# A change to a kernel

A Trainium2 kernel in Tile. Each change is traced through the code before it is run; then its result is given, and at the end why.

## The inputs

From the reference program:

~~~python
kernel_name = 'mk_gnn_preln_d1_gnn_r8_3a1a56'
_drawn_inputs = setup_inputs
def setup_inputs(seed: int=0):
    np.random.seed(seed)
    _w = jnp.asarray
    def _rec_inputs():
        import jax
        import jax.numpy as jnp
        _gk = jax.random.key(seed)
        x = -0.0009044 + 1 * jax.random.normal(jax.random.fold_in(_gk, 1), (12500, 32), jnp.float32)
        src = jax.random.randint(jax.random.fold_in(_gk, 2), (400000,), 0, 12500, jnp.int32)
        dst = jax.random.randint(jax.random.fold_in(_gk, 3), (400000,), 0, 12500, jnp.int32)
        _o = jnp.argsort(dst, stable=True)
        src = src[_o]
        dst = dst[_o]
        edge_attr_32 = 0.000196303 + 1.00016 * jax.random.normal(jax.random.fold_in(_gk, 11), (400000, 32), jnp.float32)
        return (x, src, dst, edge_attr_32)
    x, src, dst, edge_attr_32 = _rec_inputs()
    def _L0_gnn_setup():
        import jax, jax.numpy as jnp
        import numpy as np
        N_NODES = 6250
        N_EDGES = 100000
        X_DIM = 32
        E_DIM = 32
        HID = 64
        OUT = 32
        key = jax.random.key(seed)
        ks = jax.random.split(key, 6)
        x = jax.random.normal(ks[0], (N_NODES, X_DIM), dtype=jnp.float32)
        edge_index = jax.random.randint(ks[1], (2, N_EDGES), 0, N_NODES, dtype=jnp.int64)
        edge_attr = jax.random.normal(ks[2], (N_EDGES, E_DIM), dtype=jnp.float32)
        in_dim = 2 * X_DIM + E_DIM
        W1 = jax.random.normal(ks[3], (in_dim, HID), dtype=jnp.float32) * (1.0 / np.sqrt(in_dim))
        b1 = jnp.zeros((HID,), dtype=jnp.float32)
        W2 = jax.random.normal(ks[4], (HID, OUT), dtype=jnp.float32) * (1.0 / np.sqrt(HID))
        b2 = jnp.zeros((OUT,), dtype=jnp.float32)
        return {'x': x, 'edge_index': edge_index, 'edge_attr': edge_attr, 'W1': W1, 'b1': b1, 'W2': W2, 'b2': b2}
    _L0_gnn_all = _L0_gnn_setup()
    _L0_gnn_in = {k: v for k, v in _L0_gnn_all.items() if k in ('W1', 'b1', 'W2', 'b2')}
    del _L0_gnn_all
    return {'x': x, 'src': src, 'dst': dst, 'edge_attr_32': edge_attr_32, 'L0_gnn_W1': _L0_gnn_in['W1'], 'L0_gnn_b1': _L0_gnn_in['b1'], 'L0_gnn_W2': _L0_gnn_in['W2'], 'L0_gnn_b2': _L0_gnn_in['b2']}
def setup_inputs(seed=0):
    import zlib
    import numpy as np
    out = dict(_drawn_inputs(seed))
    spreads = {'L0_gnn_b1': (0.0, 0.1), 'L0_gnn_b2': (0.0, 0.1)}
    factors = {}
    for name, (base, spread) in spreads.items():
        noise = np.random.default_rng([zlib.crc32(name.encode()), seed]).standard_normal(out[name].shape)
        drawn = base * np.exp(spread * noise) if base else spread * noise
        out[name] = jnp.asarray(drawn.astype(out[name].dtype))
    for name, factor in factors.items():
        out[name] = (out[name] * factor).astype(out[name].dtype)
    return out
~~~

## The kernel

This version passes the check below.

~~~python
from contextlib import ExitStack
import concourse.bass as bass
import concourse.tile as tile
from concourse import mybir
from concourse.masks import make_identity
from concourse._compat import with_exitstack
F32 = mybir.dt.float32
F32R = mybir.dt.float32r
F16 = mybir.dt.float16
BF16 = mybir.dt.bfloat16
I32 = mybir.dt.int32
AF = mybir.ActivationFunctionType
ALU = mybir.AluOpType
AX = mybir.AxisListType
DRAM = bass.MemoryType.DRAM
PSUM = bass.MemoryType.PSUM
SP = mybir.EngineType.SP
PE = mybir.EngineType.PE
DVE = mybir.EngineType.DVE
ACT = mybir.EngineType.Activation
P = 128
N = 12500
E = 400000
D = 32
HID = 64
NT = 98
NP = P * NT
NS = 4
W = 32
C = 512
J = C // P
K = C // D
NCH = 196
S = NCH * C
SE = E // NS
TS = S // P
EP = NS * S
KEYS = 4
LOAD = 4
A1 = 7
A0 = NT // A1
MM = 4
MMC = range(NCH - 1)
SOME = 3
AHEAD = 4
BLOCK = 14
NB = NCH // BLOCK
FIRST = 16
PIECE = 2 * A0
GP = 3
ROUND = 12582912.0
LOW = 1e30
BY_ACT = range(A1 - 2, A1)
ZERO = 392
WEIGHTS = 6 * HID + D + P + 1
EPS = 1e-5
def ap(t, offset, dims):
    return bass.AP(tensor=t.tensor, offset=t.offset + offset, ap=dims)
@with_exitstack
def gnn_kernel(ctx, tc, x, src, src_mm, src_t, dst, dst_ext, lo, lo_c, ends_b, edge_attr, weights, w1, w2, b2, out):
    nc = tc.nc
    const = ctx.enter_context(tc.tile_pool(name="const", bufs=1))
    dram = ctx.enter_context(tc.tile_pool(name="dram", bufs=1, space=DRAM))
    gathered = ctx.enter_context(tc.tile_pool(name="gathered", bufs=24))
    h_d = dram.tile([NP, D], F32, name="h_d")
    q_d = dram.tile([NP, HID], F32, name="q_d")
    pen_d = dram.tile([EP], BF16, name="pen_d")
    top_d = [dram.tile([NP, D], F32, name=f"top_d{k}") for k in range(2)]
    key_d = dram.tile([len(MMC) * MM * P], F16, name="key_d")
    acc_d = dram.tile([NP, D], F32, name="acc_d")
    v_d = dram.tile([P, D], F32, name="v_d")
    xs = const.tile([P, NT, D], F32, name="xs")
    x_v = x.rearrange("(p t) f -> p t f", p=P)
    h_v = h_d.rearrange("(p t) f -> p t f", p=P)
    pieces = [slice(k, min(k + PIECE, NT)) for k in range(0, NT, PIECE)]
    nc.scalar.dma_start(xs[:, pieces[GP]], x_v[:, pieces[GP]])
    for k in range(GP):
        (nc.sync, nc.scalar)[k % 2].dma_start(xs[:, pieces[k]], x_v[:, pieces[k]])
    src_i = const.tile([P, NCH, K], I32, name="src_i")
    nc.sync.dma_start(src_i.rearrange("p c t -> p (c t)"), src)
    lo_i = const.tile([1, NCH, NS], I32, name="lo_i")
    nc.sync.dma_start(lo_i, lo_c.rearrange("(o c) s -> o c s", o=1))
    ident = const.tile([P, P], F32, name="ident")
    make_identity(nc, ident)
    counts = const.tile([P, W + A1 + A0], F32, name="counts")
    nc.gpsimd.iota(counts[:, :W], pattern=[[1, W]], base=1, channel_multiplier=0,
                   allow_small_or_imprecise_dtypes=True)
    nc.gpsimd.iota(counts[:, W:W + A1], pattern=[[1, A1]], base=0, channel_multiplier=A1,
                   allow_small_or_imprecise_dtypes=True)
    nc.gpsimd.iota(counts[:, W + A1:], pattern=[[1, A0]], base=0, channel_multiplier=0,
                   allow_small_or_imprecise_dtypes=True)
    below = const.tile([P, NCH], F32, name="below")
    for s in range(NS):
        nc.gpsimd.iota(below[s * W:(s + 1) * W], pattern=[[0, NCH]], base=0, channel_multiplier=-1,
                       allow_small_or_imprecise_dtypes=True)
    key_n = const.tile([P, A1], F32, name="key_n")
    nc.gpsimd.iota(key_n, pattern=[[-1, A1]], base=0, channel_multiplier=-A1,
                   allow_small_or_imprecise_dtypes=True)
    hs = const.tile([P, 2, A1, D, A0], F32R, name="hs")
    place_k = const.tile([P, len(MMC) * MM], F32, name="place_k")
    wt = const.tile([P, WEIGHTS], F32, name="wt")
    nc.scalar.dma_start(wt, weights)
    wq = wt[:, 0:4 * HID]
    w1a = wt[:, 4 * HID:5 * HID]
    w1c = wt[:, 5 * HID:6 * HID]
    w2x = wt[:, 6 * HID:6 * HID + D]
    b2r = wt[:, 6 * HID + D:6 * HID + D + P]
    b1c = wt[:, 6 * HID + D + P:WEIGHTS]
    ones = const.tile([P, 1], F32, name="ones")
    nc.gpsimd.memset(ones, 1.0)
    bad = const.tile([P, NB + 1, 2], F32, name="bad")
    nc.gpsimd.memset(bad[:, NB], 0.0)
    general_i = const.tile([1, 1], I32, name="general_i")
    def gather(c):
        n = min(K - MM * (c in MMC), (SE - c * C) // D)
        parts = []
        for k in range(0, n, SOME):
            parts.append(gathered.tile([P, SOME, D], F32, name="gh"))
            for i in range(min(SOME, n - k)):
                nc.gpsimd.indirect_dma_start(
                    out=parts[-1][:, i, :], out_offset=None, in_=h_d[:, :],
                    in_offset=bass.IndirectOffsetOnAxis(ap=src_i[:, c, k + i:k + i + 1], axis=0))
        return parts
    early = ctx.enter_context(tc.tile_pool(name="early", bufs=2))
    early_ps = ctx.enter_context(tc.tile_pool(name="early_ps", bufs=1, space=PSUM))
    ctx.enter_context(tc.manual_schedule(engines={SP, PE, DVE, ACT}))
    consts = early_ps.tile([P, C], F32, name="consts")[:, :W + A1 + A0]
    count_ps, key_ps, place_ps = consts[:, :W], consts[:, W:W + A1], consts[:, W + A1:]
    nc.vector.tensor_copy(consts, counts)
    keys = {}
    hots = {}
    masks = {}
    mm_rows = {}
    gh = {}
    hts = {}
    loaded_b, ats = {}, {}
    def group(out, of, last=None):
        nc.vector.tensor_scalar(out, of, 1.0 / A0, 0.5 / A0 - 0.5, op0=ALU.mult, op1=ALU.add)
        nc.vector.tensor_scalar(out, out, ROUND, None, op0=ALU.add)
        nc.vector.tensor_scalar(out if last is None else last, out, ROUND, None, op0=ALU.subtract)
    def places(start, stop):
        se = src_i[:, MMC.start + start:MMC.start + stop, K - MM:]
        pk = place_k.rearrange("p (c m) -> p c m", m=MM)[:, start:stop]
        group(pk, se)
        nc.vector.scalar_tensor_tensor(pk, pk, -float(A0), se, op0=ALU.mult, op1=ALU.add)
    def load_keys(c, queue=nc.scalar):
        if c in MMC and c % KEYS == 0:
            n = min(KEYS, MMC.stop - c)
            kb = early.tile([P, KEYS, MM * P], F16, name="kb", bufs=2)
            queue.dma_start(kb[:, :n], ap(key_d, (c - MMC.start) * MM * P,
                                           [[0, P], [MM * P, n], [1, MM * P]]))
            for k in range(n):
                keys[c + k] = kb[:, k]
    def hot_of(c):
        if c not in hots:
            hots[c] = early.tile([P, A1, MM * P], F32R, name="hot", bufs=2)
        return hots[c]
    def one_hots(c, start, stop):
        if c not in MMC:
            return
        n = stop - start
        nc.vector.tensor_tensor(hot_of(c)[:, start:stop], keys[c][:, None, :].to_broadcast([P, n, MM * P]),
                                key_ps[:, start:stop, None].to_broadcast([P, n, MM * P]), op=ALU.is_equal)
    def one_hots_act(c, groups=BY_ACT):
        if c not in MMC:
            return
        for k in groups:
            away = early.tile([P, MM * P], F32, name="away", bufs=2)
            nc.scalar.activation(away, keys[c], AF.Square, bias=key_n[:, k:k + 1])
            nc.scalar.activation(hot_of(c)[:, k], away, AF.Relu, bias=ones, scale=-1.0)
    def mask_of(c):
        if c in MMC:
            masks[c] = early.tile([P, MM, A0], F32, name="mask", bufs=2)
            nc.vector.tensor_tensor(
                masks[c], place_ps[:, None, :].to_broadcast([P, MM, A0]),
                place_k[:, (c - MMC.start) * MM:(c - MMC.start + 1) * MM, None].to_broadcast([P, MM, A0]),
                op=ALU.is_equal)
    def tile(c, m):
        if c not in MMC:
            return
        if m == 0:
            mm_rows[c] = early.tile([P, MM, D], F32, name="gm", bufs=6)
        hot = hots[c]
        e = slice(m * P, (m + 1) * P)
        po = early_ps.tile([P, C], F32, name="pv", bufs=3)[:, :D * A0]
        for k in range(A1):
            for part in range(2):
                nc.tensor.matmul(po, hot[:, k, e], hs[:, part, k].rearrange("p f a -> p (f a)"),
                                 start=(k == 0 and part == 0), stop=(k == A1 - 1 and part == 1))
        of_group = po.rearrange("p (f a) -> p f a", a=A0)
        one = early.tile([P, D, A0], F32, name="one", bufs=2)
        nc.vector.tensor_tensor(one, of_group, masks[c][:, m, None, :].to_broadcast([P, D, A0]), op=ALU.mult)
        nc.vector.tensor_reduce(mm_rows[c][:, m, :], one, axis=AX.X, op=ALU.max)
    def to_features(c, part):
        if c >= NCH:
            return
        if c not in hts:
            hts[c] = early.tile([P, K, D], F32, name="ht", bufs=4)
        ht = hts[c]
        n = min(K - MM * (c in MMC), (SE - c * C) // D)
        if part < J:
            r = slice(part * SOME, min((part + 1) * SOME, n))
            if r.start < n:
                nc.vector.transpose(ht[:, r].rearrange("p k e -> p (k e)"),
                                    gh[c][part][:, :r.stop - r.start].rearrange("p k f -> p (k f)"))
        elif c in MMC:
            nc.vector.transpose(ht[:, n:].rearrange("p k e -> p (k e)"),
                                mm_rows.pop(c).rearrange("p k f -> p (k f)"))
        elif n < K:
            nc.vector.memset(ht[:, n:], 0.0)
    def load_block(b, queue=nc.scalar):
        edges = early.tile([P, 2, NS * BLOCK, J], I32, name="di")
        queue.dma_start(edges, dst[:, b])
        ends = early.tile([P, 2, NS * BLOCK], I32, name="ends")
        queue.dma_start(ends, ap(ends_b, b * 2 * NS * BLOCK, [[0, P], [NS * BLOCK, 2], [1, NS * BLOCK]]))
        loaded_b[b] = edges[:, 0], edges[:, 1], ends[:, 0], ends[:, 1]
    def make_block(b):
        di, dn, lo_b, hi_b = loaded_b.pop(b)
        at = ats[b] = early.tile([P, NS * BLOCK, J], F32, name="at")
        step = early.tile([P, NS * BLOCK, J], F32, name="step", bufs=1)
        wide = early.tile([P, NS * BLOCK], F32, name="wide", bufs=1)
        nc.vector.tensor_tensor(at, di, lo_b[:, :, None].to_broadcast([P, NS * BLOCK, J]), op=ALU.subtract)
        nc.vector.tensor_tensor(step, di, dn, op=ALU.is_gt)
        nc.vector.tensor_reduce(bad[:, b, 0:1], step, axis=AX.XY, op=ALU.max)
        nc.vector.tensor_tensor(step, di, dn, op=ALU.not_equal)
        nc.vector.scalar_tensor_tensor(at, at, 1.0, step, op0=ALU.add, op1=ALU.mult)
        nc.vector.tensor_tensor(wide, hi_b, lo_b, op=ALU.subtract)
        nc.vector.tensor_reduce(bad[:, b, 1:2], wide, axis=AX.X, op=ALU.max)
    again = src_i.rearrange("p c t -> p (c t)").bitcast(F32).rearrange("p (t f) -> p t f", f=D)
    with tc.tile_pool(name="nodes", bufs=1) as pool, tc.tile_pool(name="nodes_ps", bufs=2, space=PSUM) as ps:
        sp = pool.tile([P, len(MMC) * MM], I32, name="sp")
        nc.scalar.dma_start(sp, src_mm)
        load_block(0, nc.sync)
        zero = early.tile([P, ZERO], F32, name="zero", bufs=1)
        nc.gpsimd.memset(zero, 0.0)
        h = pool.tile([P, NT, D], F32, name="h")
        sq = pool.tile([P, NT, D], F32, name="sq")
        eps = pool.tile([P, 1], F32, name="eps")
        nc.gpsimd.memset(eps, EPS)
        half = pool.tile([P, pieces[GP].stop - pieces[GP].start, D // 2], F32, name="half")
        lo_w = pool.tile([P, NCH], I32, name="lo_w")
        nc.scalar.dma_start(lo_w, ap(lo, 0, [[NCH, NS], [0, W], [1, NCH]]))
        shares = [(nc.gpsimd if k == GP else nc.vector, pool.tile([P, 2, PIECE], F32, name=f"st{k}"), r)
                  for k, r in enumerate(pieces)]
        def total(v, out, of):
            if v is nc.vector:
                v.tensor_reduce(out, of, axis=AX.X, op=ALU.add)
                return
            k = D // 2
            v.tensor_tensor(half, of[:, :, :k], of[:, :, k:], op=ALU.add)
            while k > 2:
                k //= 2
                v.tensor_tensor(half[:, :, :k], half[:, :, :k], half[:, :, k:2 * k], op=ALU.add)
            v.tensor_tensor(out[:, :, None], half[:, :, 0:1], half[:, :, 1:2], op=ALU.add)
        for k in (0, 1, GP, 2):
            v, st, r = shares[k]
            n = r.stop - r.start
            total(v, st[:, 0, :n], xs[:, r])
            mean = st[:, 0, :n, None].to_broadcast([P, n, D])
            if v is nc.vector:
                v.scalar_tensor_tensor(h[:, r], mean, -1.0 / D, xs[:, r], op0=ALU.mult, op1=ALU.add)
            else:
                v.tensor_scalar(st[:, 0, :n], st[:, 0, :n], 1.0 / D, None, op0=ALU.mult)
                v.tensor_tensor(h[:, r], xs[:, r], mean, op=ALU.subtract)
            nc.scalar.activation(sq[:, r], h[:, r], AF.Square)
        for v, st, r in shares:
            n = r.stop - r.start
            total(v, st[:, 1, :n], sq[:, r])
            nc.scalar.activation(st[:, 0, :n], st[:, 1, :n], AF.Sqrt, scale=1.0 / D, bias=eps)
        for v, st, r in shares:
            n = r.stop - r.start
            nc.vector.reciprocal(st[:, 1, :n], st[:, 0, :n])
            factor = st[:, 1, :n, None].to_broadcast([P, n, D])
            nc.vector.scalar_tensor_tensor(h[:, r], h[:, r], 0.0, factor, op0=ALU.max, op1=ALU.mult)
            nc.sync.dma_start(h_v[:, r], h[:, r])
        for c in range(2):
            gh[c] = gather(c)
        q_v = q_d.rearrange("(p t) o -> p t o", p=P)
        steps = [[(k, min(4, NT - k)) for k in range(t, min(t + 16, NT), 4)] for t in range(0, NT, 16)]
        hts_q = []
        def q_transpose(i):
            fours = steps[i]
            rows = fours[0][1] * D
            hp = ps.tile([P, 4, P], F32, name="hp")
            for j, (k, n) in enumerate(fours):
                nc.tensor.transpose(hp[:n * D, j], h[:, k:k + n].rearrange("p t f -> p (t f)"), ident)
            hts_q.append(pool.tile([P, 4, P], F32, name="hq", bufs=2))
            nc.vector.tensor_copy(hts_q[i][:rows, :len(fours)], hp[:rows, :len(fours)])
        def q_multiply(i):
            fours = steps[i]
            qs = pool.tile([P, 16, HID], F32, name="qs", bufs=4)
            for j in range(0, len(fours), 2):
                two = fours[j:j + 2]
                pp = ps.tile([P, 8, HID], F32, name="pp", bufs=2)
                for m, (k, n) in enumerate(two):
                    nc.tensor.matmul(pp[:, 4 * m:4 * m + n].rearrange("p t o -> p (t o)"), hts_q[i][:n * D, j + m],
                                     wq[:n * D, :n * HID], start=True, stop=True)
                k, n = two[0][0] - fours[0][0], sum(n for _, n in two)
                nc.scalar.activation(qs[:, k:k + n], pp[:, :n], AF.Copy)
            k, n = fours[0][0], sum(n for _, n in fours)
            nc.sync.dma_start(q_v[:, k:k + n], qs[:, :n])
        def parts_of(k):
            r = pieces[k]
            g = slice(r.start // A0, r.stop // A0)
            return [h[:, r].rearrange("p (g a) f -> p g a f", a=A0)] + \
                [hs[:, part, g].rearrange("p g f a -> p g a f") for part in range(2)]
        def split_1(k):
            hr, h1, _ = parts_of(k)
            nc.scalar.activation(h1, hr, AF.Copy)
        def split_2(k):
            hr, h1, h2 = parts_of(k)
            nc.vector.tensor_tensor(h2, hr, h1, op=ALU.subtract)
        for k in range(2):
            split_1(k)
            q_transpose(k)
        key = pool.tile([P, len(MMC) * MM], F32, name="key")
        key16 = pool.tile([P, len(MMC) * MM], F16, name="key16")
        group(key, sp, key16)
        nc.sync.dma_start(key_d.rearrange("(p e) -> p e", p=P), key16)
        load_keys(0, nc.sync)
        de = pool.tile([P, EP // P + 1], I32, name="de")
        nc.sync.dma_start(de, ap(dst_ext, 0, [[EP // P, P], [1, EP // P + 1]]))
        for i in range(len(steps)):
            q_multiply(i)
            if i + 2 < len(steps):
                q_transpose(i + 2)
            if i < len(pieces):
                split_2(i)
                if i + 2 < len(pieces):
                    split_1(i + 2)
        one_hots(0, 0, BY_ACT.start)
        one_hots_act(0)
        places(0, FIRST)
        mask_of(0)
        nc.vector.tensor_tensor(below, below, lo_w, op=ALU.subtract)
        pen = pool.tile([P, EP // P], BF16, name="pen")
        for k in range(0, EP // P, EP // P // 4):
            r = slice(k, k + EP // P // 4)
            nc.vector.tensor_tensor(pen[:, r], de[:, k + 1:k + 1 + EP // P // 4], de[:, r], op=ALU.not_equal)
            nc.scalar.activation(pen[:, r], pen[:, r], AF.Copy, scale=-LOW)
        nc.sync.dma_start(pen_d.rearrange("(p e) -> p e", p=P), pen)
        tile(0, 0)
        to_features(0, 0)
        one_hots_act(1, range(3, A1))
        one_hots(1, 0, 3)
        mask_of(1)
        for m in range(1, MM):
            tile(0, m)
            to_features(0, m)
        to_features(0, J)
    ea_v = edge_attr.rearrange("s f e -> (s f) e")
    with tc.tile_pool(name="edges", bufs=3) as pool, tc.tile_pool(name="edges_ps", bufs=1, space=PSUM) as ps:
        loaded = {}
        windows = {}
        ofs = {}
        bases = {}
        def load(c, queue=nc.scalar):
            if c % LOAD == 0:
                n = min(LOAD, NCH - c) * C
                ea = pool.tile([P, LOAD * C], F32, name="ea", bufs=2)
                nc.sync.dma_start(ea[:, :n], ea_v[:, c * C:c * C + n])
                db = pool.tile([P, LOAD * C], I32, name="db", bufs=2)
                pb = pool.tile([P, LOAD * C], BF16, name="pb", bufs=2)
                queue.dma_start(db[:, :n], ap(dst_ext, 1 + c * C, [[S, NS], [0, D], [1, n]]))
                queue.dma_start(pb[:, :n], ap(pen_d, c * C, [[S, NS], [0, D], [1, n]]))
                for k in range(c, min(c + LOAD, NCH)):
                    loaded[k] = [t[:, (k - c) * C:(k - c + 1) * C] for t in (ea, db, pb)]
            if c % 2 == 0:
                _, base = nc.values_load_multi_w_load_instructions(
                    lo_i[0:1, c:c + 2], engines=[SP], min_val=0, max_val=N,
                    skip_runtime_bounds_check_because="dst is a node, or N where the host pads")
                for k in range(2):
                    bases[c + k] = base[k * NS:(k + 1) * NS]
            qw = pool.tile([P, HID], F32, name="qw", bufs=8)
            for s in range(NS):
                nc.sync.dma_start(qw[s * W:(s + 1) * W, :], q_d[bass.ds(bases[c][s], W), :])
            windows[c] = qw, bases.pop(c)
        def window_hots(c):
            of = ofs[c] = pool.tile([P, C], F32, name="of", bufs=3)
            nc.scalar.activation(of, loaded[c][1], AF.Square, bias=below[:, c:c + 1])
            nc.scalar.activation(of, of, AF.Relu, bias=ones, scale=-1.0)
        def lasts(c):
            last = pool.tile([P, J, NS, W], F32, name="last", bufs=2)
            at = ats[c // BLOCK].rearrange("p (s c) j -> p s c j", s=NS)[:, :, c % BLOCK].rearrange("p s j -> p j s")
            nc.vector.tensor_tensor(last, count_ps[:, None, None, :].to_broadcast([P, J, NS, W]),
                                    at[:, :, :, None].to_broadcast([P, J, NS, W]), op=ALU.is_equal)
            return last
        def leave_1(c, sm):
            px = early_ps.tile([P, C], F32, name="pv", bufs=3).rearrange("p (j q) -> p j q", j=J)
            for j in range(J):
                nc.tensor.transpose(px[:, j, :], sm[:, j * P:(j + 1) * P], ident)
            so = pool.tile([P, J, P], F32, name="so", bufs=2)
            nc.vector.tensor_tensor(so, px, b2r[:, None, :].to_broadcast([P, J, P]), op=ALU.add)
            return so
        def leave_2(c, so, last):
            pw = early_ps.tile([P, C], F32, name="pv", bufs=3)[:, :2 * D]
            for j in range(J):
                for g in range(2):
                    nc.tensor.matmul(pw[g * 2 * W:(g + 1) * 2 * W],
                                     last[:, j, 2 * g:2 * g + 2].rearrange("p s w -> p (s w)"),
                                     so[:, j, g * 2 * D:(g + 1) * 2 * D], start=(j == 0), stop=(j == J - 1))
            wo = pool.tile([P, 2 * D], F32, name="wo")
            nc.scalar.activation(wo, pw, AF.Copy)
            _, base = windows.pop(c)
            for s in range(NS):
                g = slice(s * W, (s + 1) * W)
                nc.sync.dma_start(top_d[s % 2][bass.ds(base[s], W), :], wo[g, s % 2 * D:(s % 2 + 1) * D])
        def into_ph(ph, pairs, start, stop):
            for s in range(NS):
                g = slice(s * D, (s + 1) * D)
                for x, (w, e) in enumerate(pairs):
                    nc.tensor.matmul(ph[s][x * HID:(x + 1) * HID], w[g], e[g], start=start, stop=stop)
        def edges_into(c):
            if c < NCH:
                ph = [ps.tile([P, C], F32, name=f"ph{s}") for s in range(NS)]
                into_ph(ph, [(w1c, loaded[c + x][0]) for x in range(2)], True, False)
                return ph
        def windows_into(c, ph):
            if c < NCH:
                into_ph(ph, [(windows[c + x][0], ofs.pop(c + x)) for x in range(2)], False, False)
        for c in range(AHEAD):
            load(c, nc.sync)
        make_block(0)
        for c in range(2):
            window_hots(c)
        one_hots_act(2)
        for m in range(MM):
            tile(1, m)
            to_features(1, m)
            if m < 2:
                one_hots(2, *((0, 2), (2, BY_ACT.start))[m])
        to_features(1, J)
        for t in top_d:
            nc.scalar.dma_start(ap(t, 0, [[NT * D, P], [ZERO, NT * D // ZERO], [1, ZERO]]),
                                zero[:, None, :].to_broadcast([P, NT * D // ZERO, ZERO]))
        mask_of(2)
        ph = edges_into(0)
        windows_into(0, ph)
        sm = None
        leave = lambda: None
        for c in range(0, NCH, 2):
            a, b = c + 2, c + 3
            for k in range(a, min(a + 2, NCH)):
                gh[k] = gather(k)
            load_keys(a + 2)
            for k in range(c + AHEAD, min(c + AHEAD + 2, NCH)):
                load(k)
            b_next = (c + 3 * AHEAD) // BLOCK
            if c % LOAD and b_next < NB and b_next not in ats and b_next not in loaded_b:
                load_block(b_next)
            if a == NCH - 2:
                nc.gpsimd.tensor_tensor(again.rearrange("p (g a) f -> p g a f", a=A0),
                                        hs[:, 0].rearrange("p g f a -> p g a f"),
                                        hs[:, 1].rearrange("p g f a -> p g a f"), op=ALU.add)
            tile(a, 0)
            to_features(a, 0)
            ht = [hts.pop(c + x).rearrange("p k e -> p (k e)") for x in range(2)]
            into_ph(ph, [(w1a, ht[x]) for x in range(2)], False, True)
            hid = []
            for s in range(NS):
                hid.append(pool.tile([P, C], F32, name="hid", bufs=6))
                nc.scalar.activation(hid[s], ph[s], AF.Relu, bias=b1c)
            for k in range(a, min(a + 2, NCH)):
                window_hots(k)
            one_hots_act(b)
            one_hots(b, 0, 2)
            tile(a, 1)
            to_features(a, 1)
            one_hots(b, 2, BY_ACT.start)
            mask_of(b)
            tile(a, 2)
            to_features(a, 2)
            last = [lasts(c)]
            ph = edges_into(a)
            pv = [early_ps.tile([P, C], F32, name="pv", bufs=3) for x in range(2)]
            for s in range(NS):
                for x in range(2):
                    g = slice(x * HID, (x + 1) * HID)
                    nc.tensor.matmul(pv[x][s * D:(s + 1) * D], w2x[g], hid[s][g], start=True, stop=True)
            windows_into(a, ph)
            leave()
            sms = []
            for x in range(2):
                before = -LOW if sm is None else sm[:, C - 1:C]
                sm = pool.tile([P, C], F32, name="sm", bufs=3)
                nc.vector.tensor_tensor_scan(sm, loaded.pop(c + x)[2], pv[x], before, op0=ALU.add, op1=ALU.max)
                sms.append(sm)
            tile(a, 3)
            one_hots_act(a + 2)
            to_features(a, 3)
            to_features(a, J)
            so = leave_1(c, sms[0])
            last.append(lasts(c + 1))
            tile(b, 0)
            to_features(b, 0)
            one_hots(a + 2, 0, 2)
            leave_2(c, so, last[0])
            tile(b, 1)
            to_features(b, 1)
            so = leave_1(c + 1, sms[1])
            one_hots(a + 2, 2, BY_ACT.start)
            mask_of(a + 2)
            tile(b, 2)
            to_features(b, 2)
            if c == 2 * AHEAD:
                places(FIRST, len(MMC))
            if (c + 4) % BLOCK == 0 and (c + 4) // BLOCK < NB:
                make_block((c + 4) // BLOCK)
            tile(b, 3)
            to_features(b, 3)
            to_features(b, J)
            if c == (NB - 1) * BLOCK:
                nc.vector.tensor_scalar(bad[:, :NB, 1], bad[:, :NB, 1], float(W), None, op0=ALU.is_ge)
                nc.vector.tensor_tensor(bad[0:1, NB], lo_i[:, NCH - 1, :2], lo_i[:, 0, 2:], op=ALU.subtract)
                nc.vector.tensor_scalar(bad[0:1, NB], bad[0:1, NB], float(-W), None, op0=ALU.is_gt)
                worst = pool.tile([P, 1], F32, name="worst", bufs=1)
                nc.vector.tensor_reduce(worst, bad, axis=AX.XY, op=ALU.max)
                bp = early_ps.tile([P, C], F32, name="pv", bufs=3)[0:1, 0:1]
                nc.tensor.matmul(bp, worst, ones, start=True, stop=True)
                nc.vector.tensor_copy(general_i, bp)
            leave = lambda c=c + 1, so=so, last=last[1]: leave_2(c, so, last)
        leave()
    with tc.tile_pool(name="out", bufs=1) as pool:
        acc = pool.tile([P, NT, D], F32, name="acc")
        part = pool.tile([P, NT, D], F32, name="part")
        top_v = [t.rearrange("(p t) f -> p t f", p=P) for t in top_d]
        flag = nc.values_load(general_i[0:1, 0:1], min_val=0, max_val=P)
        with tc.If(flag > 0):
            with tc.tile_pool(name="general", bufs=1) as gp, tc.tile_pool(name="general_ps", bufs=1, space=PSUM) as ps:
                acc_v = acc_d.rearrange("(p t) f -> p (t f)", p=P)
                nc.vector.memset(acc, 0.0)
                nc.sync.dma_start(acc_v, acc.rearrange("p t f -> p (t f)"))
                lower = gp.tile([P, P], F32, name="lower")
                nc.gpsimd.iota(lower, pattern=[[-1, P]], base=0, channel_multiplier=1,
                               allow_small_or_imprecise_dtypes=True)
                nc.vector.tensor_scalar(lower, lower, 0.0, None, op0=ALU.is_gt)
                w1f = gp.tile([3 * D, HID], F32, name="w1f")
                nc.sync.dma_start(w1f, w1)
                w2f = gp.tile([HID + 1, D], F32, name="w2f")
                nc.sync.dma_start(w2f[:HID], w2)
                nc.sync.dma_start(w2f[HID:], b2[None, :])
                hid = gp.tile([HID + 1, P], F32, name="hid1")
                nc.vector.memset(hid[HID:], 1.0)
                dst_t = dst_ext[1:1 + EP].rearrange("(s t p) -> s t p", s=NS, p=P)
                ea_t = edge_attr.rearrange("s f (t p) -> s t f p", p=P)
                with tc.For_i(0, TS, 1) as i:
                    for s in range(NS):
                        d_ap = dst_t[s, bass.ds(i, 1), :]
                        dc = gp.tile([P, 1], I32, name="dc")
                        dr = gp.tile([P, P], I32, name="dr")
                        sc = gp.tile([P, 1], I32, name="sc")
                        nc.sync.dma_start(dc, d_ap.rearrange("o p -> p o"))
                        nc.sync.dma_start(dr, d_ap.to_broadcast([P, P]))
                        nc.sync.dma_start(sc, src_t[s, bass.ds(i, 1), :].rearrange("o p -> p o"))
                        xg = gp.tile([P, 2 * D], F32, name="xg")
                        for k, idx in ((0, sc), (1, dc)):
                            nc.gpsimd.indirect_dma_start(
                                out=xg[:, k * D:(k + 1) * D], out_offset=None, in_=h_d[:, :],
                                in_offset=bass.IndirectOffsetOnAxis(ap=idx[:, :1], axis=0))
                        xt = gp.tile([3 * D, P], F32, name="xt")
                        nc.sync.dma_start(xt[2 * D:], ea_t[s, bass.ds(i, 1)].rearrange("o f p -> (o f) p"))
                        pg = ps.tile([2 * D, P], F32, name="pg")
                        nc.tensor.transpose(pg, xg, ident)
                        nc.vector.tensor_copy(xt[:2 * D], pg)
                        p1 = ps.tile([HID, P], F32, name="p1")
                        nc.tensor.matmul(p1, w1f, xt, start=True, stop=True)
                        nc.scalar.activation(hid[:HID], p1, AF.Relu, bias=b1c[:HID])
                        p2 = ps.tile([P, D], F32, name="p2")
                        nc.tensor.matmul(p2, hid, w2f, start=True, stop=True)
                        ve = gp.tile([P, D], F32, name="ve")
                        nc.vector.tensor_copy(ve, p2)
                        nc.sync.dma_start(v_d, ve)
                        sb = gp.tile([P, P, D], F32, name="sb")
                        nc.sync.dma_start(sb, v_d[None, :, :].to_broadcast([P, P, D]))
                        dcf = gp.tile([P, 1], F32, name="dcf")
                        nc.vector.tensor_copy(dcf, dc)
                        eq = gp.tile([P, P], F32, name="eq")
                        nc.vector.tensor_scalar(eq, dr, dcf, None, op0=ALU.is_equal)
                        nc.vector.tensor_tensor(sb, sb, eq[:, :, None].to_broadcast([P, P, D]), op=ALU.mult)
                        top = gp.tile([P, D], F32, name="top")
                        nc.vector.tensor_reduce(top, sb.rearrange("p j f -> p f j"), axis=AX.X, op=ALU.max)
                        nc.vector.tensor_tensor(eq, eq, lower, op=ALU.mult)
                        rep = gp.tile([P, 1], F32, name="rep")
                        nc.vector.tensor_reduce(rep, eq, axis=AX.X, op=ALU.max)
                        nc.vector.scalar_tensor_tensor(rep, rep, float(NP), dcf, op0=ALU.mult, op1=ALU.add)
                        to = gp.tile([P, 1], I32, name="to")
                        nc.vector.tensor_copy(to, rep)
                        old = gp.tile([P, D], F32, name="old")
                        nc.gpsimd.indirect_dma_start(
                            out=old, out_offset=None, in_=acc_d[:, :],
                            in_offset=bass.IndirectOffsetOnAxis(ap=dc[:, :1], axis=0))
                        nc.vector.tensor_tensor(top, top, old, op=ALU.max)
                        nc.gpsimd.indirect_dma_start(
                            out=acc_d[:, :], out_offset=bass.IndirectOffsetOnAxis(ap=to[:, :1], axis=0),
                            in_=top, in_offset=None, bounds_check=NP - 1, oob_is_err=False)
                nc.sync.dma_start(acc.rearrange("p t f -> p (t f)"), acc_v)
                nc.vector.memset(part, 0.0)
                for t, of in zip(top_v, (acc, part)):
                    nc.sync.dma_start(t, of)
        for r in pieces:
            nc.sync.dma_start(acc[:, r], top_v[0][:, r])
            nc.scalar.dma_start(part[:, r], top_v[1][:, r])
        out_v = out.rearrange("(p t) f -> p t f", p=P)
        for r in pieces:
            nc.vector.tensor_tensor(acc[:, r], acc[:, r], part[:, r], op=ALU.max)
            nc.vector.tensor_tensor(acc[:, r], acc[:, r], again[:, r], op=ALU.max)
            nc.vector.tensor_tensor(acc[:, r], acc[:, r], xs[:, r], op=ALU.add)
            nc.sync.dma_start(out_v[:, r], acc[:, r])
def kernel(x, src, dst, edge_attr_32, L0_gnn_W1, L0_gnn_b1, L0_gnn_W2, L0_gnn_b2):
    import numpy as np
    import concourse.bacc as bacc
    from concourse.bass_utils import run_bass_kernel_spmd
    x, src, dst, ea = (np.asarray(a) for a in (x, src, dst, edge_attr_32))
    xp = np.zeros((NP, D), x.dtype)
    xp[:N] = x
    def stripes(a, fill):
        out = np.full((NS, S) + a.shape[1:], fill, a.dtype)
        out[:, :SE] = a.reshape((NS, SE) + a.shape[1:])
        return out
    sp = stripes(src, 0)
    dp = stripes(dst, N)
    dn = np.full((NS, S), N, dst.dtype)
    dn[:, :SE - 1] = dp[:, 1:SE]
    dn[:, SE - 1] = NP
    ep = stripes(ea, 0)
    sc = np.ascontiguousarray(sp.reshape(NS, NCH, K, D).transpose(1, 2, 0, 3).reshape(NCH, K, P))
    sm = sc[MMC.start:MMC.stop, K - MM:]
    w1, w2 = np.asarray(L0_gnn_W1), np.asarray(L0_gnn_W2)
    wt = np.zeros((P, WEIGHTS), w1.dtype)
    for a in range(4):
        g = slice(a * D, (a + 1) * D)
        wt[g, a * HID:(a + 1) * HID] = w1[D:2 * D]
        wt[g, 4 * HID:5 * HID] = w1[:D]
        wt[g, 5 * HID:6 * HID] = w1[2 * D:]
        wt[:, 6 * HID + (1 + a) * D:6 * HID + (2 + a) * D] = np.asarray(L0_gnn_b2)
    for a in range(2):
        g = slice(a * HID, (a + 1) * HID)
        wt[g, 6 * HID:6 * HID + D] = w2
        wt[g, WEIGHTS - 1] = np.asarray(L0_gnn_b1)
    arrays = {
        "x": xp,
        "src": np.ascontiguousarray(sc.transpose(2, 0, 1).reshape(P, NCH * K)),
        "src_mm": np.ascontiguousarray(sm.reshape(P, len(MMC) * MM)),
        "src_t": sp.reshape(NS, TS, P),
        "dst": np.ascontiguousarray(np.stack([a.reshape(NS, NB, BLOCK, J, P) for a in (dp, dn)])
                                    .transpose(5, 2, 0, 1, 3, 4).reshape(P, NB, 2, NS * BLOCK, J)),
        "dst_ext": np.concatenate([np.full(1, N, dst.dtype), dp.reshape(-1)]),
        "lo": np.ascontiguousarray(dp[:, ::C]),
        "lo_c": np.ascontiguousarray(dp[:, ::C].T),
        "ends": np.ascontiguousarray(np.stack([dp[:, ::C], dp[:, np.minimum(np.arange(C, S + 1, C), SE) - 1]])
                                     .reshape(2, NS, NB, BLOCK).transpose(2, 0, 1, 3)),
        "edge_attr": np.ascontiguousarray(ep.transpose(0, 2, 1)),
        "weights": wt,
        "w1": np.ascontiguousarray(L0_gnn_W1),
        "w2": np.ascontiguousarray(L0_gnn_W2),
        "b2": np.ascontiguousarray(L0_gnn_b2),
    }
    nc = bacc.Bacc("TRN2", target_bir_lowering=False, num_devices=1)
    args = [
        nc.dram_tensor(f"in_{name}", a.shape, mybir.dt.from_np(a.dtype), kind="ExternalInput").ap()
        for name, a in arrays.items()
    ]
    args.append(nc.dram_tensor("out_0", (NP, D), F32, kind="ExternalOutput").ap())
    with tile.TileContext(nc) as tc:
        gnn_kernel(tc, *args)
    r = run_bass_kernel_spmd(nc, [{f"in_{name}": a for name, a in arrays.items()}], core_ids=[0])
    return r.results[0]["out_0"][:N]
~~~

## The check

Each version is built for the chip and then run in the instruction-level simulator with its race detector on. The run must end, and the outputs must be finite and agree with the reference within bounds. A version can fail by a data race, a semaphore race, a deadlock, NaN or inf, wrong values, a read of memory that it has not written, or a refusal by the build. The simulator fills memory that was never written with NaN and refuses most reads of bytes that still belong to an earlier tile. Tile gives a tile its slot at its first write; tiles of one tag take their slots in the order in which the code first writes them, while other ready work may be reordered; a deadlock over slots is found when the kernel is built.

## Change 1, to the kernel above

~~~diff
--- before.py
+++ after.py
@@ -30,6 +30,7 @@
 C = 512
 J = C // P
 K = C // D
+HALF = K // 2
 NCH = 196
 S = NCH * C
 SE = E // NS
@@ -40,7 +41,7 @@
 A1 = 7
 A0 = NT // A1
 MM = 4
-MMC = range(NCH - 1)
+MMC = range(2, NCH - 1)
 SOME = 3
 AHEAD = 4
 BLOCK = 14
@@ -61,7 +62,7 @@
     nc = tc.nc
     const = ctx.enter_context(tc.tile_pool(name="const", bufs=1))
     dram = ctx.enter_context(tc.tile_pool(name="dram", bufs=1, space=DRAM))
-    gathered = ctx.enter_context(tc.tile_pool(name="gathered", bufs=24))
+    gathered = ctx.enter_context(tc.tile_pool(name="gathered", bufs=18))
     h_d = dram.tile([NP, D], F32, name="h_d")
     q_d = dram.tile([NP, HID], F32, name="q_d")
     pen_d = dram.tile([EP], BF16, name="pen_d")
@@ -69,6 +70,8 @@
     key_d = dram.tile([len(MMC) * MM * P], F16, name="key_d")
     acc_d = dram.tile([NP, D], F32, name="acc_d")
     v_d = dram.tile([P, D], F32, name="v_d")
+    src_i = const.tile([P, NCH, K], I32, name="src_i")
+    nc.sync.dma_start(src_i[:, :MMC.start].rearrange("p c t -> p (c t)"), src[:, :MMC.start * K])
     xs = const.tile([P, NT, D], F32, name="xs")
     x_v = x.rearrange("(p t) f -> p t f", p=P)
     h_v = h_d.rearrange("(p t) f -> p t f", p=P)
@@ -76,8 +79,7 @@
     nc.scalar.dma_start(xs[:, pieces[GP]], x_v[:, pieces[GP]])
     for k in range(GP):
         (nc.sync, nc.scalar)[k % 2].dma_start(xs[:, pieces[k]], x_v[:, pieces[k]])
-    src_i = const.tile([P, NCH, K], I32, name="src_i")
-    nc.sync.dma_start(src_i.rearrange("p c t -> p (c t)"), src)
+    nc.sync.dma_start(src_i[:, MMC.start:].rearrange("p c t -> p (c t)"), src[:, MMC.start * K:])
     lo_i = const.tile([1, NCH, NS], I32, name="lo_i")
     nc.sync.dma_start(lo_i, lo_c.rearrange("(o c) s -> o c s", o=1))
     ident = const.tile([P, P], F32, name="ident")
@@ -122,6 +124,16 @@
                     in_offset=bass.IndirectOffsetOnAxis(ap=src_i[:, c, k + i:k + i + 1], axis=0))
         return parts
     early = ctx.enter_context(tc.tile_pool(name="early", bufs=2))
+    raws = []
+    def raw_gather(i):
+        raws.append(early.tile([P, HALF, D], F32, name="xg", bufs=3))
+        for k in range(HALF):
+            nc.gpsimd.indirect_dma_start(
+                out=raws[i][:, k, :], out_offset=None, in_=x[:, :],
+                in_offset=bass.IndirectOffsetOnAxis(ap=src_i[:, i // 2, i % 2 * HALF + k:i % 2 * HALF + k + 1],
+                                                    axis=0))
+    for i in range(3):
+        raw_gather(i)
     early_ps = ctx.enter_context(tc.tile_pool(name="early_ps", bufs=1, space=PSUM))
     ctx.enter_context(tc.manual_schedule(engines={SP, PE, DVE, ACT}))
     consts = early_ps.tile([P, C], F32, name="consts")[:, :W + A1 + A0]
@@ -144,7 +156,7 @@
         group(pk, se)
         nc.vector.scalar_tensor_tensor(pk, pk, -float(A0), se, op0=ALU.mult, op1=ALU.add)
     def load_keys(c, queue=nc.scalar):
-        if c in MMC and c % KEYS == 0:
+        if c in MMC and (c - MMC.start) % KEYS == 0:
             n = min(KEYS, MMC.stop - c)
             kb = early.tile([P, KEYS, MM * P], F16, name="kb", bufs=2)
             queue.dma_start(kb[:, :n], ap(key_d, (c - MMC.start) * MM * P,
@@ -237,44 +249,48 @@
         sq = pool.tile([P, NT, D], F32, name="sq")
         eps = pool.tile([P, 1], F32, name="eps")
         nc.gpsimd.memset(eps, EPS)
-        half = pool.tile([P, pieces[GP].stop - pieces[GP].start, D // 2], F32, name="half")
         lo_w = pool.tile([P, NCH], I32, name="lo_w")
         nc.scalar.dma_start(lo_w, ap(lo, 0, [[NCH, NS], [0, W], [1, NCH]]))
-        shares = [(nc.gpsimd if k == GP else nc.vector, pool.tile([P, 2, PIECE], F32, name=f"st{k}"), r)
-                  for k, r in enumerate(pieces)]
-        def total(v, out, of):
-            if v is nc.vector:
-                v.tensor_reduce(out, of, axis=AX.X, op=ALU.add)
-                return
-            k = D // 2
-            v.tensor_tensor(half, of[:, :, :k], of[:, :, k:], op=ALU.add)
-            while k > 2:
-                k //= 2
-                v.tensor_tensor(half[:, :, :k], half[:, :, :k], half[:, :, k:2 * k], op=ALU.add)
-            v.tensor_tensor(out[:, :, None], half[:, :, 0:1], half[:, :, 1:2], op=ALU.add)
+        shares = [(pool.tile([P, 2, PIECE], F32, name=f"st{k}"), r) for k, r in enumerate(pieces)]
+        def total(out, of):
+            nc.vector.tensor_reduce(out, of, axis=AX.X, op=ALU.add)
+        def norm_1(st, sq, h, of):
+            n = of.shape[1]
+            total(st[:, 0, :n], of)
+            nc.vector.scalar_tensor_tensor(h, st[:, 0, :n, None].to_broadcast([P, n, D]), -1.0 / D, of,
+                                           op0=ALU.mult, op1=ALU.add)
+            nc.scalar.activation(sq, h, AF.Square)
+        def norm_2(st, sq):
+            n = sq.shape[1]
+            total(st[:, 1, :n], sq)
+            nc.scalar.activation(st[:, 0, :n], st[:, 1, :n], AF.Sqrt, scale=1.0 / D, bias=eps)
+        def norm_3(st, h):
+            n = h.shape[1]
+            nc.vector.reciprocal(st[:, 1, :n], st[:, 0, :n])
+            nc.vector.scalar_tensor_tensor(h, h, 0.0, st[:, 1, :n, None].to_broadcast([P, n, D]),
+                                           op0=ALU.max, op1=ALU.mult)
+        raw_st, raw_sq = {}, {}
+        def raw_1(i):
+            raw_st[i] = early.tile([P, 2, HALF], F32, name="xt", bufs=2)
+            if i // 2 not in hts:
+                hts[i // 2] = early.tile([P, K, D], F32, name="ht", bufs=4)
+            raw_sq[i] = hts[i // 2][:, i % 2 * HALF:(i % 2 + 1) * HALF]
+            norm_1(raw_st[i], raw_sq[i], raws[i], raws[i])
+        def raw_2(i):
+            norm_2(raw_st[i], raw_sq[i])
+        def raw_3(i):
+            norm_3(raw_st[i], raws[i])
+            nc.vector.transpose(raw_sq[i].rearrange("p k e -> p (k e)"),
+                                raws[i].rearrange("p k f -> p (k f)"))
         for k in (0, 1, GP, 2):
-            v, st, r = shares[k]
-            n = r.stop - r.start
-            total(v, st[:, 0, :n], xs[:, r])
-            mean = st[:, 0, :n, None].to_broadcast([P, n, D])
-            if v is nc.vector:
-                v.scalar_tensor_tensor(h[:, r], mean, -1.0 / D, xs[:, r], op0=ALU.mult, op1=ALU.add)
-            else:
-                v.tensor_scalar(st[:, 0, :n], st[:, 0, :n], 1.0 / D, None, op0=ALU.mult)
-                v.tensor_tensor(h[:, r], xs[:, r], mean, op=ALU.subtract)
-            nc.scalar.activation(sq[:, r], h[:, r], AF.Square)
-        for v, st, r in shares:
-            n = r.stop - r.start
-            total(v, st[:, 1, :n], sq[:, r])
-            nc.scalar.activation(st[:, 0, :n], st[:, 1, :n], AF.Sqrt, scale=1.0 / D, bias=eps)
-        for v, st, r in shares:
-            n = r.stop - r.start
-            nc.vector.reciprocal(st[:, 1, :n], st[:, 0, :n])
-            factor = st[:, 1, :n, None].to_broadcast([P, n, D])
-            nc.vector.scalar_tensor_tensor(h[:, r], h[:, r], 0.0, factor, op0=ALU.max, op1=ALU.mult)
+            st, r = shares[k]
+            norm_1(st, sq[:, r], h[:, r], xs[:, r])
+        for st, r in shares:
+            norm_2(st, sq[:, r])
+        for st, r in shares:
+            norm_3(st, h[:, r])
             nc.sync.dma_start(h_v[:, r], h[:, r])
-        for c in range(2):
-            gh[c] = gather(c)
+        raw_1(0)
         q_v = q_d.rearrange("(p t) o -> p t o", p=P)
         steps = [[(k, min(4, NT - k)) for k in range(t, min(t + 16, NT), 4)] for t in range(0, NT, 16)]
         hts_q = []
@@ -317,21 +333,27 @@
         key16 = pool.tile([P, len(MMC) * MM], F16, name="key16")
         group(key, sp, key16)
         nc.sync.dma_start(key_d.rearrange("(p e) -> p e", p=P), key16)
-        load_keys(0, nc.sync)
+        load_keys(MMC.start, nc.sync)
         de = pool.tile([P, EP // P + 1], I32, name="de")
         nc.sync.dma_start(de, ap(dst_ext, 0, [[EP // P, P], [1, EP // P + 1]]))
         for i in range(len(steps)):
             q_multiply(i)
             if i + 2 < len(steps):
                 q_transpose(i + 2)
+            if i < 6:
+                (raw_2, raw_3, raw_1)[i % 3](i // 3 + i % 3 // 2)
+            if i == 1:
+                raw_gather(3)
             if i < len(pieces):
                 split_2(i)
                 if i + 2 < len(pieces):
                     split_1(i + 2)
-        one_hots(0, 0, BY_ACT.start)
-        one_hots_act(0)
+        raw_2(2)
+        one_hots(2, 0, BY_ACT.start)
+        raw_3(2)
+        one_hots_act(2)
         places(0, FIRST)
-        mask_of(0)
+        mask_of(2)
         nc.vector.tensor_tensor(below, below, lo_w, op=ALU.subtract)
         pen = pool.tile([P, EP // P], BF16, name="pen")
         for k in range(0, EP // P, EP // P // 4):
@@ -339,15 +361,6 @@
             nc.vector.tensor_tensor(pen[:, r], de[:, k + 1:k + 1 + EP // P // 4], de[:, r], op=ALU.not_equal)
             nc.scalar.activation(pen[:, r], pen[:, r], AF.Copy, scale=-LOW)
         nc.sync.dma_start(pen_d.rearrange("(p e) -> p e", p=P), pen)
-        tile(0, 0)
-        to_features(0, 0)
-        one_hots_act(1, range(3, A1))
-        one_hots(1, 0, 3)
-        mask_of(1)
-        for m in range(1, MM):
-            tile(0, m)
-            to_features(0, m)
-        to_features(0, J)
     ea_v = edge_attr.rearrange("s f e -> (s f) e")
     with tc.tile_pool(name="edges", bufs=3) as pool, tc.tile_pool(name="edges_ps", bufs=1, space=PSUM) as ps:
         loaded = {}
@@ -423,19 +436,14 @@
         make_block(0)
         for c in range(2):
             window_hots(c)
-        one_hots_act(2)
-        for m in range(MM):
-            tile(1, m)
-            to_features(1, m)
-            if m < 2:
-                one_hots(2, *((0, 2), (2, BY_ACT.start))[m])
-        to_features(1, J)
+        raw_1(3)
         for t in top_d:
             nc.scalar.dma_start(ap(t, 0, [[NT * D, P], [ZERO, NT * D // ZERO], [1, ZERO]]),
                                 zero[:, None, :].to_broadcast([P, NT * D // ZERO, ZERO]))
-        mask_of(2)
         ph = edges_into(0)
         windows_into(0, ph)
+        raw_2(3)
+        raw_3(3)
         sm = None
         leave = lambda: None
         for c in range(0, NCH, 2):
~~~

### Trace

1. Hunks in order.
 - `HALF = 8` is new, and `MMC` becomes `range(2, 195)`, 193 chunks. That alters `key_d`, `place_k`, `sp`, `key`, `key16`, `src_mm`.
 - `gathered` goes from 24 to 18 slots.
 - The load of `src_i` is split at column 32.
 - `raw_gather` is new: tag `xg` in `early`, 3 slots, gathers from `x`, three of them issued early.
 - `load_keys` counts from `MMC.start`.
 - The normalisation becomes `norm_1/2/3`, all on DVE and ACT; `half` goes. `raw_1/2/3` add tag `xt` (2 slots) and use `ht`.
 - `gather(0)` and `gather(1)` go; raw steps are put into the q loop.
 - The first one-hots and mask are for chunk 2; tiles and features of chunks 0 and 1 go.
 - In the `edges` section `raw_1(3)`, `raw_2(3)`, `raw_3(3)` are added, and the work on chunk 1 goes.

2. Keys. `key_d` holds 193·4·128 = 98816 elements, and `key16` is [128, 772], the same count. `load_keys(2)` fills keys 2 to 5. In the loop `load_keys(c + 4)` fires at c = 2 (chunks 6 to 9), c = 6, and last c = 190, where 194 − 2 = 192 divides by 4 and n = min(4, 195 − 194) = 1. `one_hots(a + 2)` at c = 0 needs keys[4], which is present; at c = 2 it needs keys[6], just loaded. The third `kb`, at c = 6, waits for readers of keys[5] in c = 2. This closes.

3. Places. `places(0, 16)` covers chunks 2 to 17 through `src_i[:, 2:18, 12:]`. `places(16, 193)` at c = 8 covers 18 to 194, and the masks made up to then are for at most chunk 12. `mask_of` indexes (c − 2)·4. This closes.

4. Chunk 0 and 1 sources. `src_i[:, :2]` is written by the first DMA before the gathers, from `src[:, :32]`. `raw_gather(i)` uses chunk i // 2 and columns from i % 2·8, so i = 0 to 3 covers both chunks' 16 columns. Rows come from `x`, an input of NP rows, so every index is in bounds. The partition order is that of the other gathers.

5. Raw steps in the loop of seven. i = 0: `raw_2(0)`; 1: `raw_3(0)`, then `raw_gather(3)`; 2: `raw_1(1)`; 3: `raw_2(1)`; 4: `raw_3(1)`; 5: `raw_1(2)`; after the loop `raw_2(2)` and `raw_3(2)`. Does `raw_gather(3)` block on a slot? It takes the slot of `raws[0]`, whose last reader is the transpose in `raw_3(0)`, emitted earlier and not dependent on the fourth gather. `xt` slots likewise turn over after `raw_3(0)` and `raw_3(1)`. No cycle here.

6. Numbers of the raw path: mean removed, squares, Sqrt with 1/D and EPS, reciprocal, `max` with 0 times the factor, then 32×32 transposes of 256 columns. That is the layout `to_features` gives. `sq` lives in the half of `ht` that the transpose later overwrites, after `norm_2` has read it. The in-place write of `raws[i]` is elementwise at equal addresses. Values agree.

7. `ht` slots: hts[0] and hts[1] are written by `raw_1(0)` and `raw_1(2)`; hts[2] and hts[3] follow in c = 0, after which 0 and 1 are free. `gathered`: two chunks use 8 parts per trip, and 18 slots hold two trips. hots[2] and hots[3] fill two slots, and hots[4] comes after `tile(2, 3)`. `hots[2]` gets groups 0 to 4 from DVE and 5, 6 from ACT. All close.

8. Space, in 32-byte steps per partition. `const` 60384, `gathered` 6912, `early` 68416 (with `xg` 3072 and `xt` 128): 135712. `nodes` adds 73920, making 209632. `edges` adds 76576 (`ea` 16384, `db` 16384, `pb` 8192, `qw` 2048, `of` 6144, `last` 4096, `so` 4096, `wo` 768, `hid` 12288, `sm` 6144, `worst` 32), making 212288. The Trainium skill's SBUF page gives about 208 KiB usable, about 212,800. It fits by about 500 bytes, if nothing unseen is allocated. PSUM is unchanged at 8 banks.

9. Names that outlive their pool. What does `raw_2(3)` read, now in the `edges` section? `norm_2` ends `nc.scalar.activation(st[:, 0, :n], st[:, 1, :n], AF.Sqrt, scale=1.0 / D, bias=eps)`. `st` is `xt` in `early`, `sq` is `ht` in `early`: both alive. But `eps = pool.tile([P, 1], F32, name="eps")` belongs to `pool` of `with tc.tile_pool(name="nodes", bufs=1)`. That block ends before `ea_v = ...`. The last use of `eps` in the earlier version was inside the block; here one use is after it. `raw_1(3)` and `raw_3(3)` use no tile of `nodes`.

10. What follows from that read? A tile's release depends on all its accessors, so the release of `eps` includes the Sqrt of `raw_2(3)`. The memory of `nodes` is taken by `edges`: 76576 bytes against 73920, so the bytes of `eps` lie under some `edges` slot. The `edges` tiles wait for what they cover to be released. ACT is in the manual schedule, so its order is that of the code: `window_hots(0)`, `window_hots(1)`, the Square of `raw_1(3)`, then the Sqrt. `window_hots(0)` reads `db` and writes `of`, both `edges` tiles. If these wait for the `nodes` release, the release waits for the Sqrt, and the Sqrt waits behind `window_hots(0)` on ACT: a cycle.

11. Must the cycle include `eps`'s own bytes only? If tags were laid out in calling order, `eps` at offset 28192 falls in the second `db` slot (24576 to 32768), first written by `load(4)` after `raw_2(3)`. With release per byte range that layout escapes. With release of the pool as a whole it does not, and with another layout it may not. The placement rule is not in the printed lines. If the release instead ignored the late reader, the Sqrt would read bytes that another tile owns or that are released.

12. Forecast. Keys, places, raw gathers, slots and space close. The certain fault in the code is `bias=eps` read through `raw_2(3)` after its pool has closed. With releases that depend on all accessors, and ACT and SP held in code order, the likely form is a cycle between the release of `nodes` memory and the `edges` tiles ahead of the Sqrt, found at the build. A refused read of stale bytes comes second, and an escape by layout third.

Verdict before the run: it deadlocks (chance of passing: 14 in 100).

### Result

The version deadlocked.

~~~text
DeadlockException: Deadlock detected!
Tile gh_1369 (needed by I-1372, InstDMACopy from kernel.py::122) is waiting for a slot of tag 'gh' (without tag= or offset=, a tile's tag is its name) of pool 'gathered' (bufs=18); all of that tag's slots are held by gh_1002, gh_1012, gh_1022, gh_1349, gh_1359, gh_570, gh_580, gh_590, gh_600, gh_610, gh_620, gh_630, gh_640, gh_952, gh_962, gh_972, gh_982, gh_992.
If the tiles on a line above must be live at the same time, raise bufs= for their tag or give some of them another tag.
  line 672, in kernel: with tile.TileContext(nc) as tc:
~~~

## Trying a fix

Steps 9 and 10 found it: `raw_2(3)` reads `eps` of `nodes` after that pool closes. The likely cycle stops DVE before `to_features(2, 0)`. gh_570 and the other 17 slots of `gh` stay held, and Pool stops at gh_1369. `eps` needs a pool that stays open.

~~~diff
--- before.py
+++ after.py
@@ -248,5 +248,5 @@
         h = pool.tile([P, NT, D], F32, name="h")
         sq = pool.tile([P, NT, D], F32, name="sq")
-        eps = pool.tile([P, 1], F32, name="eps")
+        eps = early.tile([P, 1], F32, name="eps", bufs=1)
         nc.gpsimd.memset(eps, EPS)
         lo_w = pool.tile([P, NCH], I32, name="lo_w")
~~~

With `eps` in `early`, as `zero` already is, no tile of `nodes` is read after its block, so its release no longer needs the late Sqrt behind `window_hots(0)`. The tile adds 32 bytes per partition to the `edges` stage: 212320 of about 212992. The remaining risks are an unseen allocation and a wait of another kind, since the message lists only `gh`; the slot counts of the other tags close. Chance of passing: 84 in 100.

The patched version passed the check.

The patched version passed, so the late read of `eps` was the fault the check met; it was not run on a chip. The patch cures it and keeps every part of the change, `raw_2(3)` in the `edges` section included, for one padded 32-byte tile held to the end of `early`. `const` would have served as well. The exact cycle was a guess at waits that are not printed, and the run does not show it.

## Why change 1 failed

Two rules decide the case. In Tile a tile's release depends on all its accessors, and memory of a closed pool passes to the next one only through those releases. The engines named in `manual_schedule(engines={SP, PE, DVE, ACT})` keep code order.

Before the change each use of `eps` stood inside the `nodes` block, so nothing of `edges` came ahead of it on ACT. The change put `window_hots(0)` and `window_hots(1)` ahead of one use.

On a chip. The build stops while the instructions are being ordered, so no program exists and nothing reaches a chip.

The trace in hindsight. Steps 9 and 10 decided it: the late read of `eps`, and the ACT order that likely closes the cycle. Step 10's "If these wait for the `nodes` release" and step 11's layouts rested on a guess about waits that are not printed; the result settles that the version built did not escape, and that the refused read which step 12 put second did not come.

Step 7's "18 slots hold two trips" holds as arithmetic: four parts for each of two chunks, 8 a trip, 16 for two. It did not foresee that the message would name `gh`, but the patched version leaves those slots alone.

Recount of step 8: 135712 + 76576 = 212288, about 500 below about 212,800. The 32 bytes for `eps` in `early` make 212320, and the patched version was built with them.

To carry over. When work is moved past the end of a pool's `with` block, list every tile its helpers read, closures' constants included, and check that none belongs to that pool. A slot message may name only the tag where the stall surfaced.
